# A change to a kernel

A Trainium2 kernel in raw Bass. Each change is traced through the code before it is run; then its result is given, and at the end why.

## The inputs

From the reference program:

~~~python
kernel_name = 'mk_xattn_seq_d4_seqx_r4_0947b1'
~~~

The reference program's inputs, by name, type and shape:

~~~text
x: float32 [4, 512, 256]
ctx_1024: float32 [4, 512, 256]
mask_BxSxS_ik0: int32 [4, 512, 512]
mask_BxSxS2_if1: int32 [4, 512, 512]
mask_BxSxS2_ik0: int32 [4, 512, 512]
L0_xattn_Wq1: float32 [16, 256, 16]
L0_xattn_Wk1: float32 [16, 256, 16]
L0_xattn_Wv1: float32 [16, 256, 16]
L0_xattn_Wq2: float32 [16, 256, 16]
L0_xattn_Wk2: float32 [16, 256, 16]
L0_xattn_Wv2: float32 [16, 256, 16]
L0_xattn_ln1_g: float32 [256]
L0_xattn_ln1_b: float32 [256]
L0_xattn_ln2_g: float32 [256]
L0_xattn_ln2_b: float32 [256]
L0_xattn_ln3_g: float32 [256]
L0_xattn_ln3_b: float32 [256]
L0_xattn_fc1_w: float32 [256, 256]
L0_xattn_fc1_b: float32 [256]
L0_xattn_fc2_w: float32 [256, 256]
L0_xattn_fc2_b: float32 [256]
L1_xattn_norm1_w: float32 [256]
L1_xattn_norm2_w: float32 [256]
L1_xattn_norm3_w: float32 [256]
L1_xattn_sa_wq: float32 [256, 256]
L1_xattn_sa_wk: float32 [256, 256]
L1_xattn_sa_wv: float32 [256, 256]
L1_xattn_sa_wo: float32 [256, 256]
L1_xattn_ca_wq: float32 [256, 256]
L1_xattn_ca_wk: float32 [256, 256]
L1_xattn_ca_wv: float32 [256, 256]
L1_xattn_ca_wo: float32 [256, 256]
L1_xattn_gate_w: float32 [8, 256]
L1_xattn_exp_w1: float32 [8, 1024, 256]
L1_xattn_exp_w2: float32 [8, 256, 1024]
L1_xattn_sh_w1: float32 [1024, 256]
L1_xattn_sh_w2: float32 [256, 1024]
L2_xattn_sa_wq: float32 [256, 256]
L2_xattn_sa_bq: float32 [256]
L2_xattn_sa_wk: float32 [256, 256]
L2_xattn_sa_bk: float32 [256]
L2_xattn_sa_wv: float32 [256, 256]
L2_xattn_sa_bv: float32 [256]
L2_xattn_sa_wo: float32 [256, 256]
L2_xattn_sa_bo: float32 [256]
L2_xattn_ca_wq: float32 [256, 256]
L2_xattn_ca_bq: float32 [256]
L2_xattn_ca_wk: float32 [256, 256]
L2_xattn_ca_bk: float32 [256]
L2_xattn_ca_wv: float32 [256, 256]
L2_xattn_ca_bv: float32 [256]
L2_xattn_ca_wo: float32 [256, 256]
L2_xattn_ca_bo: float32 [256]
L2_xattn_ff_w1: float32 [256, 1024]
L2_xattn_ff_b1: float32 [1024]
L2_xattn_ff_w2: float32 [1024, 256]
L2_xattn_ff_b2: float32 [256]
L2_xattn_ln1_g: float32 [256]
L2_xattn_ln1_b: float32 [256]
L2_xattn_ln2_g: float32 [256]
L2_xattn_ln2_b: float32 [256]
L2_xattn_ln3_g: float32 [256]
L2_xattn_ln3_b: float32 [256]
L3_xattn_Wq: float32 [256, 256]
L3_xattn_bq: float32 [256]
L3_xattn_Wk: float32 [256, 256]
L3_xattn_bk: float32 [256]
L3_xattn_Wv: float32 [256, 256]
L3_xattn_bv: float32 [256]
L3_xattn_gamma: float32 [256]
L3_xattn_beta: float32 [256]
~~~

## The kernel

This version passes the check below. Parts that the changes do not touch are left out, as marked.

~~~python
from contextlib import ExitStack
import concourse.bass as bass
from concourse import mybir
F32 = mybir.dt.float32
F32R = mybir.dt.float32r
BF16 = mybir.dt.bfloat16
I32 = mybir.dt.int32
U32 = mybir.dt.uint32
ALU = mybir.AluOpType
ACT = mybir.ActivationFunctionType
AX = mybir.AxisListType
B, S, D = 4, 512, 256
P = 128
KB = D // P
QT = S // P
NT = B * QT
E, HID = 8, 4 * D
HB = HID // P
SLOTS = 512
G = SLOTS // P
GS = 2 * G
BIG = float(2 ** 66)
# ... lines 23 to 26 left out
class Stage:
    def __init__(self, name, dk=16, causal=False, mask=None, length=False, kv="self", rms=False,
                 wo=False, bias=False, ln=True, eps=1e-5):
        self.name, self.dk, self.causal, self.mask, self.length = name, dk, causal, mask, length
# ... lines 31 to 35 left out
        self.halves = QT * self.couples
# ... lines 37 to 44 left out
ATT = [
    Stage("L0 self", causal=True, length=True),
    Stage("L0 cross", length=True, kv="mctx"),
    Stage("L1 self", mask=0, rms=True, wo=True, ln=False),
    Stage("L1 cross", mask=1, kv="ctx", rms=True, wo=True, ln=False),
    Stage("L2 self", mask=2, wo=True, bias=True),
    Stage("L2 cross", mask=1, kv="ctx", wo=True, bias=True),
# ... lines 52 to 56 left out
class Feed:
    def __init__(self, hb):
# ... lines 59 to 62 left out
        self.ahead = 2
FEED = {"f2": Feed(HB)}
ORDER = ["a0", "a1", "f0", "a2", "a3", "moe", "a4", "a5", "f2", "a6"]
BLOCKS = [["a0", "a1", "a2", "a3"], ["moe"], ["a4", "a5"], ["f2"], ["a6"]]
class Signal:
    def __init__(self, sem, per, unit=1, after=None):
        self.sem, self.per, self.unit, self.base = sem, per, unit, {}
        total = self.start = 1 if unit == 1 else 0
        for st in ORDER:
            self.base[st] = total
            total += (per.get(st, 0) * B + (after or {}).get(st, 0)) * unit
        self.total = total
    def at(self, st, b, k):
        b, off = b if isinstance(b, tuple) else (b, 0)
        per = self.per.get(st, 0) * self.unit
        return b * per + (self.base[st] + off * per + k * self.unit)
class Tally:
    def __init__(self, sem, unit=1):
        self.sem, self.unit, self.count, self.value = sem, unit, 0, {}
# ... lines 82 to 84 left out
    def at(self, *key):
        return self.sem, self.value.get(key, 0)
# ... lines 87 to 89 left out
def timetable(a):
    h, out = a.halves, []
# ... lines 92 to 95 left out
    for u in range(QT):
        out += [(u * h + 1, "oT", 0, u - 1), (u * h, "stack", 0, u + 3),
# ... lines 98 to 100 left out
    out += [(1, "maskld", 1, 0), (9, "maskcv", 1, 0),
            (10, "maskld", 1, 1), (14, "maskcv", 1, 1)]
# ... lines 103 to 108 left out
    out += [(9, "fx", -1, 0), (10, "fx", -1, 1), (13, "fh", -1, 0), (15, "fh", -1, 1)]
    out += [(18 + 2 * qt, "fy", -1, qt) for qt in range(QT)] + [(19 + 2 * qt, "fl", -1, qt) for qt in range(QT)]
    out += [(0, "wload", 0, 0), (1, "wscale", 0, 0), (2 * h + 3, "rawload", 0, 0)]
    return out
RAW = {"a0": "f0", "a2": "moe", "a4": "f2"}
def wanted(work, a, st, b):
    n = int(st[1:])
    return {"ot": a.wo, "y": a.wo, "ln": a.ln, "len": a.length, "qz": a.length, "pen": a.length, "maskld": a.mask is not None,
            "maskcv": a.mask is not None, "mT": a.mask is not None, "cnld": a.kv == "mctx",
            "c": a.kv == "mctx", "kvld": a.kv == "ctx", "tokens": a.rms or a.length, "norms": a.rms,
# ... lines 119 to 124 stand in the diff
    halves = ATT[int(stages[0][1:])].halves
    couples = halves // QT
    for j in range(4 * base - 6, 4 * end + 2):
        m, u = divmod(j, 4)
        def there(g):
            return base <= g // 4 < end
        beside = {}
        for st in stages:
            for t, work, ahead, n in timetable(ATT[int(st[1:])]):
                beside.setdefault(t, []).append((st, work, ahead, n))
        for h in range(halves):
            if there(j):
                yield ("ST", j, h)
            if there(j + 2):
                yield ("S", j + 2, h)
            if there(j):
                yield ("exp", j, h)
            for of, work, ahead, n in beside.get(u * halves + h, []):
                if work in ("oT", "stack", "split", "m", "mrows"):
                    if of == stages[0] and there(4 * m + n):
# ... lines 145 to 154 stand in the diff
                    yield ("PV", j, kb)
                if kb < 0 and there(j - 1):
                    yield ("PV", j - 1, QT - 1)
RINGED = {"x": "AD", "c": "AD", "q": "DD", "k": "DD", "V": "AA", "len": "AA", "m": "AA", "on": "DDDD",
          "ot": "AAAA", "y": "DDDD", "mT": "AAAA", "fx": "AD", "fh": "AA", "fy": "DDDD"}
def build(nc, io, ctx):
    def sb(name, shape, dt):
        return ctx.enter_context(nc.sbuf_tensor(name, shape, dt))
    def sem(name):
        return ctx.enter_context(nc.semaphore(name))
# ... lines 165 to 173 left out
    att = {f"a{n}": s for n, s in enumerate(ATT)}
    X = sb("X", [P, NT, D], F32)
# ... lines 176 to 223 left out
    c_hi = tally("c_hi")
    c_split = tally("c_split")
    c_stack = [tally(f"c_stack{n}", 16) for n in range(4)]
    c_mrows = [tally("c_mrows0", 16), tally("c_mrows1", 16)]
    c_keep = tally("c_keep")
    c_squares = tally("c_squares")
    c_sums = tally("c_sums")
    c_normed = tally("c_normed")
    c_cn = tally("c_cn", 16)
    c_cs = tally("c_cs")
    c_kv = tally("c_kv", 16)
    c_mask = tally("c_mask", 16)
    c_maskb = tally("c_maskb")
    c_swap = tally("c_swap", 16)
    c_selz = sem("c_selz")
    c_qz = tally("c_qz")
    c_pen = tally("c_pen")
    c_mean = tally("c_mean")
    c_root = tally("c_root")
    c_centred = tally("c_centred")
    c_done = tally("c_done")
    c_out = tally("c_out", 16)
    c_var = signal("c_var", feed=QT)
    c_rstd = signal("c_rstd", feed=QT)
    c_xh = signal("c_xh", feed=QT)
    c_xout = signal("c_xout", feed=QT)
# ... lines 250 to 299 left out
    m_sum = [sem(f"m_sum{b}") for b in range(B)]
    m_x = sem("m_x")
    spread_rows = nc.dram_tensor("moe_tokens", (NT * P, D), F32).ap()
    total = nc.dram_tensor("moe_total", ((NT + 2) * P, D), F32).ap()
    def tile(b, qt):
        return X[:, bass.ds(times(b, QT, qt), 1), :].rearrange("p o d -> p (o d)")
    x_done = {}
    def wait_x(eng, st, b):
        before = ORDER[ORDER.index(st) - 1]
        if st == "a0":
            eng.wait_ge(*((c_x0, 16) if type(b) is int and b == 0 else (c_x, 16)))
        elif before == "moe":
            eng.wait_ge(m_x, b + 1)
        elif before in FEED:
# ... lines 314 to 324 left out
    def gain(pool, st, b, qt, gamma, beta):
        pool.wait_ge(c_xh.sem, c_xh.at(st, b, qt + 1))
        pool.tensor_tensor(xh[:, qt % 2, :], xh[:, qt % 2, :], gamma, ALU.mult)
# ... lines 328 to 335 left out
    def centre(dve, st, b, qt):
# ... lines 337 to 339 left out
        dve.tensor_scalar(xh[:, r, :], y[:, r, :], mv[:, r, 0:1], rstd[:, r, :], ALU.subtract,
                          ALU.mult).then_inc(c_xh.sem, 1)
    def load_feed(sp, st):
        if st == "moe":
            sp.dma_start(raw[:, :], io["moew"][E:E + 1, :, :].rearrange("o p n -> (o p) n")).then_inc(c_raw, 16)
            return
        hb = D // P if st == "f0" else HB
        sp.dma_start(wcolf[:, 0:hb], io[f"{st}col"]).then_inc(c_rawb, 16)
        sp.dma_start(wrowf[:, :, :], io[f"{st}row"]).then_inc(c_rawb, 16)
        sp.dma_start(raw[:, 0:hb * P * 2 * KB], io[f"{st}w"]).then_inc(c_raw, 16)
    def attention_block(mem, stages):
        def sb(name, shape, dt):
            return mem.enter_context(nc.sbuf_tensor(f"{name}_{stages[0]}", shape, dt))
        base = sum(B * len(s) for s in BLOCKS[:BLOCKS.index(stages)] if s[0][0] == "a")
        units = {base + n: unit for n, unit in enumerate((st, b) for st in stages for b in range(B))}
        a0 = att[stages[0]]
        heads, slot, group, couples, halves = a0.heads, a0.slot, a0.per_group, a0.couples, a0.halves
        first, last = stages[0] == ORDER[0], stages[-1] == ORDER[-1]
        length = any(att[st].length for st in stages)
        masked = any(att[st].mask is not None for st in stages)
        number = sum(s[0][0] == "a" for s in BLOCKS[:BLOCKS.index(stages)])
        xs = sb("xs", [P, QT, D], F32)
        xT = sb("xT", [P, KB, S], F32)
        kvT = sb("kvT", [P, KB, S], F32)
        parts = sb("parts", [P, KB, 4, S], F32R)
        high, low = {"q": 1, "k": 2}, {"q": 0, "k": 3}
        stacks = sb("stacks", [P, GS, 2, S], F32R)
        Q, K = stacks[:, :, 0, :], stacks[:, :, 1, :]
        narrow = sb("narrow", [64, 2, S], F32R)
        mrow, fixed = narrow[0:8, :, :], narrow[32:64, :, :].bitcast(F32)
# ... lines 370 to 372 left out
        probT = sb("probT", [P, 2, group, S], F32)
        oT = sb("oT", [P, G, S], F32)
# ... lines 375 to 377 left out
        if masked:
            ints = sb("ints", [P, QT, D], F32)
            maski = ints[:, :, :].rearrange("p q d -> p (q d)").bitcast(I32).rearrange("p (q n) -> p q n", q=2)
            maskb = sb("maskb", [P, 2, QT, S], BF16)
# ... lines 382 to 392 left out
        x2T = xs[:, :, :].rearrange("p q d -> p (q d)").rearrange("p (k n) -> p k n", k=KB)
        hT = [o[:, :, :].rearrange("p r d -> p (r d)"), oTn[:, :, :, :].rearrange("p r k n -> p (r k n)")]
        block = mem.enter_context(nc.Block())
        work = list(schedule(stages, base))
        ring, turns = {}, []
        for kind, j, n in work:
# ... lines 399 to 402 left out
            elif kind in RINGED:
                ring[kind, j, n] = len(turns)
                by = "D" if kind == "V" and att[units[j][0]].bias else RINGED[kind][n]
# ... lines 406 to 411 left out
        def fresh(j):
            m = j // 4
            return length and not att[units[m][0]].length and att[units[m - 1][0]].length
        def stack_transfers(j):
            return 9 if att[units[j // 4][0]].length or fresh(j) else 7
        for kind, j, n in work:
# ... lines 418 to 422 left out
            if kind == "oT":
# ... lines 424 to 428 left out
            if kind == "stack":
                for _ in range(stack_transfers(j)):
                    c_stack[j % 4].mark(j)
            if kind == "mrows":
                for _ in range(2):
                    c_mrows[j % 2].mark(j)
            if kind == "tokens":
                a = att[units[j][0]]
                if a.length:
                    c_keep.mark(j)
                if a.kv == "mctx":
                    c_cs.mark(j)
                if a.rms:
                    c_squares.mark(j)
            if kind == "norms":
                c_sums.mark(j)
                c_normed.mark(j)
            if kind == "cnld":
                c_cn.mark(j)
            if kind == "kvld":
                c_kv.mark(j)
            if kind == "maskld":
                c_mask.mark(j, n)
            if kind == "maskcv":
                c_maskb.mark(j, n)
            if kind == "mT" and n == QT - 1:
                for _ in range(2):
                    c_swap.mark(j)
            if kind == "qz":
                c_qz.mark(j, n)
            if kind == "pen":
                c_pen.mark(j, n)
            if kind == "ln":
                c_mean.mark(j, n)
                c_root.mark(j, n)
                c_centred.mark(j, n)
                c_done.mark(j, n)
                x_done[(*units[j], n)] = c_done.at(j, n)
                if last and n == QT - 1:
                    c_out.mark(j)
            if kind == "fl":
                c_mean.mark("f0", j, n)
                c_root.mark("f0", j, n)
                c_centred.mark("f0", j, n)
                c_done.mark("f0", j, n)
                x_done["f0", units[j][1], n] = c_done.at("f0", j, n)
            if kind == "y" and not att[units[j][0]].ln:
                x_done[(*units[j], n)] = c_rD.at("y", j, n)
        def scores_bank(j, h):
            return SB[((j - 4 * base) * halves + h) % 2]
        def halves_before(j, h, n):
            return divmod(j * halves + h - n, halves)
# ... lines 481 to 488 stand in the diff
                sp.dma_start(wcol[:, k, :], io[f"col{n}"]).then_inc(c_w[k], 16)
                sp.dma_start(wrow[:, k, :, :], io[f"row{n}"]).then_inc(c_w[k], 16)
            def same(src, count):
                return src.unsqueeze(1).to_broadcast([src.shape[0], count, src.shape[1]])
            def stack(j):
                m, u = divmod(j, 4)
                blk = u // 2
                done = c_stack[j % 4].sem
                sp.wait_ge(*c_hi.at("k", m, blk))
                sp.wait_ge(*c_rD.at("k", m, blk))
                if j >= 4 * base + 4:
                    sp.wait_ge(*c_st.at(j - 4, halves - 1))
# ... lines 501 to 507 left out
                if att[units[m][0]].length:
# ... lines 509 to 523 left out
                                 mrow[4 * t:4 * t + 4, j % 2, :].bitcast(F32)).then_inc(done, 16)
            if first:
                tokens = io["x"].rearrange("b (q p) d -> p (b q) d", p=P)
                sp.dma_start(X[:, 0:QT, :], tokens[:, 0:QT, :]).then_inc(c_x0, 16)
                sp.dma_start(identf[:, :], io["identf"]).then_inc(c_first, 16)
                weights(0)
                for dst, name in ((identb, "identb"), (causal, "causal"), (iota, "iota"), (gw, "gw"),
                                  (iota8, "iota8"), (norm3, "norm3")):
                    sp.dma_start(dst[(slice(None),) * len(dst.shape)], io[name]).then_inc(c_const, 16)
                sp.dma_start(X[:, QT:NT, :], tokens[:, QT:NT, :]).then_inc(c_x, 16)
                weights(1)
# ... lines 535 to 543 stand in the diff
                         same(fixed[0:2, 1 if length else 0, :], GS)).then_inc(c_static, 16)
            sp.wait_ge(c_static, 48 * (number + 1))
            for kind, j, n in work:
                if kind == "stack":
                    stack(j)
                if kind == "mrows":
                    minimum_rows(j)
                if kind == "kvld":
                    _, b, _, _ = stage_of(j)
                    sp.wait_ge(*c_ring.at("V", j - 1, 1))
                    sp.dma_start(kvT[:, :, :], io["ctxT"][b:b + 1, :, :, :]
                                 .rearrange("o p k n -> (o p) k n")).then_inc(c_kv.sem, 16)
                if kind == "cnld":
                    _, b, _, _ = stage_of(j)
                    sp.wait_ge(*c_ring.at("c", j - 1, 1))
# ... lines 559 to 570 stand in the diff
                        sp.wait_ge(*c_stack[3].at(4 * j - 1))
                    for r in range(2):
                        sp.dma_start(maskS[64 * r:64 * r + 64, j % 2, :, :],
                                     maskT[64 - 64 * r:128 - 64 * r, j % 2, :, :]).then_inc(c_swap.sem, 16)
                if kind == "wload":
                    st, b, _, _ = stage_of(j)
                    before = ORDER[ORDER.index(st) - 1]
                    sp.wait_ge(*x_done[f"a{int(st[1:]) - 1}", B - 1, QT - 1])
                    weights(int(st[1:]) + 1)
                if kind == "rawload":
                    st, _, _, _ = stage_of(j)
                    if st == "a0":
                        sp.wait_ge(m_cleared, 32)
                    if st == "a2":
                        sp.wait_ge(*c_rD.at("fy", base + 7, QT - 1))
                    load_feed(sp, RAW[st])
                if kind == "ln" and last and n == QT - 1:
                    _, b, _, _ = stage_of(j)
                    for t in range(QT):
                        sp.wait_ge(*c_done.at(j, t))
                    sp.dma_start(io["out"][b:b + 1, :, :].rearrange("o (q p) d -> p (o q) d", p=P),
                                 X[:, b * QT:(b + 1) * QT, :]).then_inc(c_out.sem, 16)
# ... lines 593 to 595 left out
        def _(pool):
            def scale(n):
                a, k = ATT[n], n % 2
                wait_weights(pool, n)
                wq = wt[:, k, :, WQ:WK]
                pool.tensor_scalar(wq, wq, -a.dk ** -0.5, None, ALU.mult)
                pool.tensor_scalar(wcol[:, k, 0:KB], wcol[:, k, 0:KB], -a.dk ** -0.5, None, ALU.mult)
# ... lines 603 to 621 left out
            def first_query(j, blk):
# ... lines 623 to 627 left out
                pool.tensor_tensor(qz[:, blk, :, :], parts[:, blk, 1::-1, 0:1].bitcast(F32).to_broadcast([P, 2, 32]),
                                   selz[:, :].unsqueeze(1).to_broadcast([P, 2, 32]), ALU.mult).then_inc(c_qz.sem, 1)
            def lengths(j, blk):
# ... lines 631 to 633 left out
                pool.tensor_scalar(energy[:, blk, :], energy[:, blk, :], 0.0, -1.0, ALU.is_equal, ALU.mult)
# ... lines 635 to 646 left out
                pool.tensor_scalar(lens[:, blk, 2:3], lens[:, blk, 1:2], 0.0, BIG, ALU.mult, ALU.add)
                pool.drain()
                if j > base:
                    before = 4 * (j - 1) + 2 * blk + 1
                    pool.wait_ge(*c_stack[before % 4].at(before))
                pool.tensor_scalar(pen[:, blk, :], iota[0:8, :], lens[:, blk, 0:1], lens[:, blk, 2:3], ALU.is_ge, ALU.mult)\
                    .then_inc(c_pen.sem, 1)
            for kind, j, n in work:
# ... lines 655 to 658 left out
                if kind == "wscale":
                    st, _, _, _ = stage_of(j)
                    scale(int(st[1:]) + 1)
                if kind == "tokens":
                    st, b, a, _ = stage_of(j)
                    tiles = X[:, b * QT:(b + 1) * QT, :]
                    if a.rms:
# ... lines 666 to 668 left out
                        pool.tensor_tensor(xs[:, :, :], tiles, tiles, ALU.mult).then_inc(c_squares.sem, 1)
                    if a.kv == "mctx":
                        pool.wait_ge(*c_keep.at(j))
                        pool.wait_ge(*c_cn.at(j))
                        pool.tensor_tensor(cn[:, :, :], cn[:, :, :], keep[:, 1, b * QT:(b + 1) * QT].unsqueeze(2)
                                           .to_broadcast([P, QT, D]), ALU.mult).then_inc(c_cs.sem, 1)
                if kind == "norms":
                    st, b, a, _ = stage_of(j)
                    pool.wait_ge(*c_sums.at(j))
                    pool.tensor_tensor(rs4[:, :], ms[:, :], minus_half[:, :], ALU.pow)
                    pool.drain()
                    pool.tensor_tensor(xs[:, :, :], X[:, b * QT:(b + 1) * QT, :],
                                       rs4[:, :].unsqueeze(2).to_broadcast([P, QT, D]), ALU.mult)\
                        .then_inc(c_normed.sem, 1)
# ... lines 683 to 689 stand in the diff
                    r = n % 2
                    key = (j, n) if kind == "ln" else ("f0", j, n)
                    gamma, beta = (wrow[:, k, 2, :], wrow[:, k, 3, :]) if kind == "ln" else (wrowf[:, 1, :], wrowf[:, 2, :])
                    if kind == "fl" and j == base + 4 and n == 0:
                        pool.wait_ge(c_rawb, 32)
                    pool.wait_ge(*c_mean.at(*key))
                    pool.tensor_tensor(ve[:, r, :], mv[:, r, 1:2], eps_of[a.eps], ALU.add)
                    pool.drain()
                    pool.tensor_tensor(rstd[:, r, :], ve[:, r, :], minus_half[:, 0:1], ALU.pow)\
                        .then_inc(c_root.sem, 1)
                    pool.wait_ge(*c_centred.at(*key))
                    pool.tensor_tensor(xh[:, r, :], xh[:, r, :], gamma, ALU.mult)
# ... lines 702 to 704 left out
        def _(pe):
# ... lines 706 to 710 left out
            def key_scores(j, h):
                m, u = divmod(j, 4)
                _, _, a, _ = stage_of(m)
# ... lines 714 to 718 left out
                for e in range(2):
                    rows, g = a.place(u, 2 * p + e)
                    last = pe.matmul(scores_bank(j, h)[:, e, q0:S], K[rows, g, kb * P:(kb + 1) * P],
                                     Q[rows, g, q0:S], start=True, stop=not (a.causal or a.mask is not None))
                if not (a.causal or a.mask is not None):
                    last.then_inc(c_st.sem, 1)
            def key_penalties(j, h):
                m, u = divmod(j, 4)
                _, _, a, _ = stage_of(m)
                kb, _ = divmod(h, couples)
                q0 = a.since(kb)
                if a.mask is not None and u == 0 and h == 0:
                    pe.wait_ge(*c_rA.at("mT", m, QT - 1))
                    pe.wait_ge(*c_swap.at(m))
                for e in range(2):
# ... lines 734 to 736 left out
                    if a.mask is not None:
# ... lines 738 to 741 left out
                if a.causal or a.mask is not None:
                    last.then_inc(c_st.sem, 1)
            def query_scores(j, n):
                m, u = divmod(j, 4)
                _, _, a, _ = stage_of(m)
# ... lines 747 to 763 left out
            def outputs(j, kb):
                m, u = divmod(j, 4)
                _, _, a, _ = stage_of(m)
# ... lines 767 to 773 left out
                for x in range(group):
                    c = (u * group + x) * slot
                    last = pe.matmul(OB[x * slot:(x + 1) * slot, q0:S], V[:, m % 2, kb, c:c + slot],
                                     probT[:, kb % 2, x, q0:S], start=(kb == 0), stop=(kb == QT - 1))
# ... lines 778 to 782 left out
            for kind, j, n in work:
# ... lines 784 to 791 left out
                if kind not in RINGED:
                    continue
                bank_free(kind, j, n)
                out = bank(kind, j, n)
                if kind == "m":
# ... lines 797 to 801 left out
                    continue
                st, b, a, k = stage_of(j)
                if kind == "x":
# ... lines 805 to 809 left out
                    for qt in range(QT):
                        src = xs[:, qt, :] if a.rms else X[:, b * QT + qt, :]
# ... lines 812 to 839 left out
                if kind == "mT":
                    if n == 0:
                        pe.wait_ge(*c_maskb.at(j, 1))
                    for qt in range(QT):
                        last = pe.matmul(out[:, qt * P:(qt + 1) * P], maskb[:, j % 2, qt, n * P:(n + 1) * P],
# ... lines 845 to 852 left out
                if kind == "fx":
                    if n == 0:
                        pe.wait_ge(*c_done.at(j, QT - 1))
                    for qt in range(QT):
                        last = pe.transpose(out[:, qt * P:(qt + 1) * P], X[:, b * QT + qt, n * P:(n + 1) * P],
# ... lines 858 to 872 left out
                if kind == "on":
                    pe.wait_ge(*c_oT.at(4 * j + 3))
                    for g in range(G):
                        last = pe.transpose(out[:, g * P:(g + 1) * P], oT[:, g, n * P:(n + 1) * P], identf[:, :])
# ... lines 877 to 886 left out
                last.then_inc(c_ring.sem, 1)
        @block.scalar
        def _(act):
            if first:
                for s in (c_thigh, c_whigh, c_high):
                    act.sem_inc(s.sem, s.start)
            for kind, j, n in work:
                if kind == "exp":
                    m, u = divmod(j, 4)
                    _, _, a, _ = stage_of(m)
# ... lines 897 to 902 stand in the diff
                                   bias=0.0, scale=-1.0).then_inc(c_exp.sem, 1)
# ... lines 904 to 909 stand in the diff
                if kind == "m":
                    act.wait_ge(*c_ring.at("m", j, 0))
                    act.wait_ge(*c_mrows[j % 2].at(j - 2))
                    act.activation(mrow[:, j % 2, :], bank("m", j, 0)[0:8, :], ACT.Copy).then_inc(c_rA.sem, 1)
                if kind == "len":
                    act.wait_ge(*c_ring.at("len", j, n))
                    act.wait_ge(*c_pen.at(j - 1, n))
                    act.activation(energy[:, n, :], bank("len", j, n)[0:8, :], ACT.Copy).then_inc(c_rA.sem, 1)
                if kind == "fx" and n == 0:
                    act.wait_ge(*c_ring.at("fx", j, 0))
# ... lines 920 to 926 left out
                if kind not in ("x", "c", "q", "k", "V", "mT", "ot"):
                    continue
                st, b, a, k = stage_of(j)
# ... lines 930 to 940 left out
                if kind in ("q", "k"):
# ... lines 942 to 945 left out
                    if j > base:
# ... lines 947 to 950 left out
                if kind == "V" and not a.bias:
                    if j == base and n == 0:
# ... lines 953 to 967 left out
        def _(dve):
            def moments_of(n):
                r = n % 2
                dve.drain()
                dve.bn_stats(bn[:, r, :], y[:, r, :])
                dve.drain()
                dve.bn_aggr(mv[:, r, :], bn[:, r, :]).then_inc(c_mean.sem, 1)
            if first:
                for s in (c_var, c_xh, c_tlow, c_wlow, c_low, c_hD):
                    dve.sem_inc(s.sem, s.start)
                dve.memset(selz[:, :], 0.0)
                dve.drain()
# ... lines 980 to 985 stand in the diff
                    m, u = divmod(j, 4)
                    _, _, a, _ = stage_of(m)
                    qt, p = divmod(n, couples)
                    w = a.width(qt)
                    if a.mask is not None and u == 0 and n == 0:
                        dve.wait_ge(*c_maskb.at(m, 1))
                    for e in range(2):
                        out = negm[:, j % 3, qt, 2 * p + e:2 * p + e + 1]
                        sc = bank("S", j, n, e)[:, 0:w]
                        dve.wait_ge(*c_ring.at("S", j, n, e))
                        if a.mask is None:
                            least = dve.tensor_reduce(out, sc, AX.X, ALU.min)
                        else:
                            least = dve.tensor_tensor_reduce(sc, sc, maskb[:, m % 2, qt, :], 1.0, BIG * 2, ALU.add,
                                                             ALU.min, out)
                        least.then_inc(c_rD.sem, 1)
                if kind == "split":
# ... lines 1003 to 1005 left out
                    dve.tensor_scalar(mx[:, j % 2, :, 0:8:apart], negm[:, j % 3, :, :], -1.0, None, ALU.mult)
                    dve.drain()
                    dve.scalar_tensor_tensor(out=mx[:, j % 2, :, 1:8:apart], in0=negm[:, j % 3, :, :], scalar=-1.0,
                                             in1=mx[:, j % 2, :, 0:8:apart].bitcast(F32), op0=ALU.mult,
                                             op1=ALU.subtract).then_inc(c_split.sem, 1)
                if kind not in ("tokens", "norms", "x", "c", "q", "k", "V", "on", "y", "ln", "fx", "fy", "fl"):
                    continue
                st, b, a, k = stage_of(j)
                which = int(st[1:])
                if kind == "tokens" and a.length:
                    wait_x(dve, st, b)
                    dve.tensor_reduce(amax[:, which, :], X[:, b * QT:(b + 1) * QT, :], AX.X, ALU.max,
# ... lines 1018 to 1020 left out
                                      ALU.is_gt).then_inc(c_keep.sem, 1)
                if kind == "norms":
                    dve.wait_ge(*c_squares.at(j))
                    dve.tensor_reduce(ss[:, :], xs[:, :, :], AX.X, ALU.add)
                    dve.drain()
                    dve.tensor_scalar(ms[:, :], ss[:, :], 1.0 / D, 1e-5, ALU.mult, ALU.add).then_inc(c_sums.sem, 1)
                if kind == "x" and n == 1:
                    dve.wait_ge(*c_ring.at("x", j, 1))
                    if a.rms:
                        dve.wait_ge(c_ready, which + 1)
                        dve.tensor_scalar(xT[:, 1, :], bank("x", j, 1)[:, :], wcol[:, k, 5:6], None,
# ... lines 1032 to 1037 stand in the diff
                if kind in ("q", "k"):
                    col = n + (KB if kind == "k" else 0)
                    if n == 0 and kind == "q":
                        dve.wait_ge(c_ready, which + 1)
                    dve.wait_ge(*c_hi.at(kind, j, n))
                    dve.scalar_tensor_tensor(
                        out=parts[:, n, low[kind], :], in0=bank(kind, j, n)[:, :],
                        scalar=wcol[:, k, col:col + 1], in1=parts[:, n, high[kind], :].bitcast(F32),
                        op0=ALU.add, op1=ALU.subtract).then_inc(c_rD.sem, 1)
                if kind == "V" and a.bias:
                    if j == base and n == 0:
# ... lines 1049 to 1055 left out
                if kind == "on":
# ... lines 1057 to 1064 left out
                    if a.length:
                        dve.scalar_tensor_tensor(out=given, in0=view[:, :, 0:a.dk],
                                                 scalar=keep[:, which, b * QT + n:b * QT + n + 1], in1=share,
                                                 op0=ALU.mult, op1=ALU.mult).then_inc(c_rD.sem, 1)
                    else:
                        dve.tensor_tensor(given, view[:, :, 0:a.dk], share, ALU.mult).then_inc(c_rD.sem, 1)
# ... lines 1071 to 1087 left out
                if kind == "fy":
# ... lines 1089 to 1094 left out
                    dve.scalar_tensor_tensor(out=y[:, n % 2, :], in0=junk[:, :],
                                             scalar=keep[:, 0, b * QT + n:b * QT + n + 1], in1=tile(b, n),
                                             op0=ALU.mult, op1=ALU.add)
                    moments_of(n)
                if kind in ("ln", "fl"):
# ... lines 1100 to 1103 left out
                    dve.tensor_scalar(xh[:, r, :], y[:, r, :], mv[:, r, 0:1], rstd[:, r, :], ALU.subtract,
                                      ALU.mult).then_inc(c_centred.sem, 1)
    def feed_block(mem, stages):
        st = stages[0]
        f = FEED[st]
        def sb(name, shape, dt):
            return mem.enter_context(nc.sbuf_tensor(f"{name}_{st}", shape, dt))
        tokens = sb("tokens", [P, 2, KB, B * S], F32R)
# ... lines 1112 to 1125 left out
        def _(pool):
# ... lines 1127 to 1133 left out
        def _(pe):
            for b in range(B):
                for kb in range(KB):
                    j = b * KB + kb
                    if j == 0:
                        wait_x(pe, st, B - 1)
                    if j >= 4:
                        pe.wait_ge(c_tlow.sem, c_tlow.at(st, 0, j - 3))
                    for qt in range(QT):
                        last = pe.transpose(RING[j % 4][:, qt * P:(qt + 1) * P],
                                            X[:, b * QT + qt, kb * P:(kb + 1) * P], identf[:, :])
                    last.then_inc(c_turned.sem, 1)
            pe.wait_ge(c_tlow.sem, c_tlow.at(st, 0, QT * KB))
            for m in range(f.blocks + f.ahead):
# ... lines 1148 to 1159 left out
                i = m - f.ahead
# ... lines 1161 to 1173 left out
        def _(act):
            act.wait_ge(c_rawb, 64)
            wait_x(act, st, B - 1)
# ... lines 1177 to 1192 left out
        def _(dve):
            def add(unit):
                for t in range(QT):
# ... lines 1196 to 1199 left out
                    dve.tensor_tensor(y[:, t % 2, :], junk[:, :], X[:, n, :], ALU.add)
# ... lines 1201 to 1206 left out
            wait_x(dve, st, B - 1)
            for j in range(QT * KB):
                b, kb = j // KB, j % KB
                dve.wait_ge(c_thigh.sem, c_thigh.at(st, 0, j + 1))
                dve.scalar_tensor_tensor(
                    out=tokens[:, 1, kb, b * S:(b + 1) * S], in0=RING[j % 4],
                    scalar=1.0, in1=tokens[:, 0, kb, b * S:(b + 1) * S].bitcast(F32),
                    op0=ALU.mult, op1=ALU.subtract).then_inc(c_tlow.sem, 1)
# ... lines 1215 to 1219 left out
            for m in range(f.blocks):
# ... lines 1221 to 1223 left out
                i = m - f.ahead + 1
# ... lines 1225 to 1227 left out
    def routed_block(mem):
# ... lines 1229 to 1235 left out
        tokens = sb("tokens", [P, 2, KB, B * S], F32R)
# ... lines 1237 to 1250 left out
        expert_i = sb("expert_i", [P, TILES], I32)
# ... lines 1252 to 1255 left out
        lanes, count_i = y[:, 1, 0:P], y[:, 1, P:2 * P].bitcast(I32)
# ... lines 1257 to 1263 left out
        placei = free[:, 128:128 + 6 * NT].bitcast(I32).rearrange("p (k t) -> p k t", k=3)
# ... lines 1265 to 1271 left out
        def xs(b):
            return area[:, b * QT * D:(b + 1) * QT * D].rearrange("p (q d) -> p q d", q=QT)
# ... lines 1274 to 1297 left out
        TURN = RING[3]
        rank = TURN[:, 0:P].rearrange("p (n e) -> p n e", e=E)
        sums = TURN[:, P:2 * P].rearrange("p (n e) -> p n e", e=E)
        inverse = TURN[:, 2 * P:2 * P + 2 * HALVES]
        RANK_AT, INVERSE_AT, ROWS_AT = 6, 15, 1
        @block.sync
        def _(sp):
            for b in range(B):
                sp.wait_ge(m_xs, b + 1)
                sp.dma_start(spread_rows[b * QT * P:(b + 1) * QT * P, :].rearrange("(q p) d -> p q d", p=P), xs(b))\
                    .then_inc(m_store, 16)
            sp.wait_ge(m_tiles, 1)
            for i in range(TILES):
                e = sp.value_load(expert_i[0:1, i:i + 1], min_val=0, max_val=E)
                for c in range(4):
                    sp.wait_ge(m_wlow, 4 * i + c + 1)
# ... lines 1314 to 1322 stand in the diff
                pool.wait_ge(m_mean, b + 1)
                pool.tensor_tensor(rs4[:, :], ms[:, :], minus_half[:, :], ALU.pow)
                pool.drain()
                pool.tensor_tensor(xs(b), X[:, b * QT:(b + 1) * QT, :],
                                   rs4[:, :].unsqueeze(2).to_broadcast([P, QT, D]), ALU.mult).then_inc(m_xs, 1)
            pool.memset(ones, 1.0)
            pool.iota(count_i, pattern=[[1, P]], base=0, channel_multiplier=0)
            pool.drain()
            pool.tensor_copy(lanes, count_i)
            pool.drain()
            pool.iota(count_i[:, 0:NT], pattern=[[P, NT]], base=1, channel_multiplier=1)
            pool.iota(count_i[:, NT:NT + 2], pattern=[[P, 2]], base=NT * P + 1, channel_multiplier=1)
# ... lines 1335 to 1345 left out
            def scatter(i):
# ... lines 1347 to 1351 left out
                for j in range(2):
                    pool.indirect_dma_start(
                        out=total[:, :], in_=scaled(i, j), in_offset=None, compute_op=ALU.add,
# ... lines 1355 to 1368 left out
        def _(pe):
            def logits(b):
# ... lines 1371 to 1379 left out
                if b == B - 1:
# ... lines 1381 to 1448 left out
            def ranks():
# ... lines 1450 to 1453 left out
                pe.matmul(sums, ones, member[:, 2, :, :], start=True, stop=True).then_inc(m_rank, 1)
            def inverses(k):
                pe.wait_ge(m_onehot, k + 1)
                _, _, lane, pair = onehot(k)
# ... lines 1458 to 1461 left out
            for b in range(B):
                for kb in range(KB):
# ... lines 1464 to 1468 left out
                    for qt in range(QT):
                        last = pe.transpose(RING[j % 4][:, qt * P:(qt + 1) * P], xs(b)[:, qt, kb * P:(kb + 1) * P],
# ... lines 1471 to 1474 left out
            logits(B - 1)
# ... lines 1476 to 1489 left out
        def _(act):
# ... lines 1491 to 1507 left out
            wait_x(act, "moe", B - 1)
            for j in range(QT * KB):
                b, kb = j // KB, j % KB
                if kb == 0:
                    for n in (0, 1) if b == 0 else (b + 1,) if b + 1 < QT else ():
                        act.activation(xs(n), X[:, n * QT:(n + 1) * QT, :], ACT.Square).then_inc(m_square, 1)
# ... lines 1514 to 1539 left out
        def _(dve):
# ... lines 1541 to 1545 left out
            def mean_square(b):
                dve.drain()
                dve.wait_ge(m_square, b + 1)
                dve.tensor_reduce(ss[:, :], xs(b), AX.X, ALU.add)
# ... lines 1550 to 1552 left out
                dve.tensor_scalar(ms[:, :], ss[:, :], 1.0 / D, 1e-5, ALU.mult, ALU.add).then_inc(m_mean, 1)
            def add(unit):
                for t in range(QT):
                    n = unit * QT + t
                    dve.wait_ge(m_unit, n + 1)
                    dve.tensor_tensor(X[:, n, :], unit_out(t), X[:, n, :], ALU.add).then_inc(m_added, 1)
# ... lines 1559 to 1572 left out
            def members():
# ... lines 1574 to 1576 left out
                for c in range(2):
                    dve.tensor_tensor(member[:, c, :, :], iota8[:, :].unsqueeze(1).to_broadcast([P, NT, E]),
                                      chosen[:, c, :].unsqueeze(2).to_broadcast([P, NT, E]), ALU.is_equal)
# ... lines 1580 to 1582 left out
            def gates():
# ... lines 1584 to 1588 left out
                dve.tensor_tensor(gate[:, 1, :], gap[:, 1, :], gate[:, 0, :], ALU.mult)
            def extents():
                dve.wait_ge(m_rank, 1)
                dve.tensor_reduce(many[:, :], sums.rearrange("p n e -> p e n"), AX.X, ALU.add)
                dve.tensor_scalar(spans[:, 2, :], iota8[:, :], float(SL), None, ALU.mult)
# ... lines 1594 to 1597 left out
                dve.tensor_reduce(spans[:, 0, :], grid[:, 0:E, :], AX.X, ALU.add)
                dve.drain()
                dve.tensor_tensor(grid[:, 0:E, :], upto[:, :, :], spans[:, 0, :].unsqueeze(1).to_broadcast([P, E, E]),
                                  ALU.mult)
                dve.drain()
                dve.tensor_reduce(spans[:, 1, :], grid[:, 0:E, :], AX.X, ALU.add)
            def experts():
# ... lines 1605 to 1609 left out
                dve.tensor_reduce(expert_f[:, :], grid[:, :, :], AX.X, ALU.add)
                dve.tensor_scalar(spans[:, 2, :], spans[:, 2, :], float(SL), None, ALU.mult)
                dve.drain()
                dve.tensor_copy(expert_i[:, :], expert_f[:, :]).then_inc(m_tiles, 1)
            def places():
                dve.tensor_tensor(lg[:, :, :], rank, spans[:, 2, :].unsqueeze(1).to_broadcast([P, NT, E]), ALU.add)
                dve.drain()
                for c in range(2):
                    dve.tensor_tensor(member[:, c, :, :], member[:, c, :, :], lg[:, :, :], ALU.mult)
                dve.drain()
                for c in range(2):
                    dve.tensor_reduce(place[:, c, :], member[:, c, :, :], AX.X, ALU.add)
# ... lines 1622 to 1629 left out
            def onehots(k):
                c, n = divmod(k * QT, NT)
                number, weight, lane, _ = onehot(k)
# ... lines 1633 to 1638 left out
                dve.tensor_tensor(weight, lanes[:, 0:HALVES].unsqueeze(1).to_broadcast([P, QT, HALVES]),
                                  high.to_broadcast([P, QT, HALVES]), ALU.is_equal)
                dve.tensor_tensor(lane, lanes.unsqueeze(1).to_broadcast([P, QT, P]),
                                  low.to_broadcast([P, QT, P]), ALU.is_equal)
                dve.drain()
                dve.tensor_tensor(number, weight, token_no[:, n:n + QT].unsqueeze(2).to_broadcast([P, QT, HALVES]),
                                  ALU.mult)
                dve.drain()
                dve.tensor_tensor(weight, weight, gate[:, c, n:n + QT].unsqueeze(2).to_broadcast([P, QT, HALVES]),
                                  ALU.mult).then_inc(m_onehot, 1)
            def addresses():
# ... lines 1650 to 1652 left out
                for j in range(2):
                    dve.tensor_scalar(lost[:, 0, j:HALVES:2], inverse[:, j:HALVES:2], 0.0, spare[:, j:j + 1],
                                      ALU.is_equal, ALU.mult)
# ... lines 1656 to 1685 left out
            wait_x(dve, "moe", B - 1)
            mean_square(0)
            for j in range(QT * KB):
                b, kb = j // KB, j % KB
                if kb == 0 and b + 1 < B:
                    mean_square(b + 1)
                dve.wait_ge(m_thigh, j + 1)
                dve.scalar_tensor_tensor(
                    out=tokens[:, 1, kb, b * S:(b + 1) * S], in0=RING[j % 4], scalar=norm3[:, kb:kb + 1],
                    in1=tokens[:, 0, kb, b * S:(b + 1) * S].bitcast(F32), op0=ALU.mult, op1=ALU.subtract)\
# ... lines 1696 to 1700 left out
            for s in range(STEPS):
# ... lines 1702 to 1705 left out
                if 0 <= nxt < TILES:
                    wlow(nxt, at)
                    if at == ROWS_AT:
                        dve.wait_ge(m_rowhigh, (nxt + 1) * KB)
                        for kb in range(KB):
                            dve.scalar_tensor_tensor(
                                out=rowsT[:, nxt % 2, 1, kb, :], in0=TURN[:, kb * SL:(kb + 1) * SL],
                                scalar=norm3[:, kb:kb + 1], in1=rowsT[:, nxt % 2, 0, kb, :].bitcast(F32),
                                op0=ALU.mult, op1=ALU.subtract).then_inc(m_rowlow, 1)
                if s < SHARED:
                    route(s)
# ... lines 1717 to 1726 stand in the diff
                feed_block(mem, stages)
            elif stages[0] == "moe":
                routed_block(mem)
            else:
                attention_block(mem, stages)
def kernel(**inputs):
    import ml_dtypes
    import numpy as np
    import concourse.bacc as bacc
    from concourse.bass_utils import run_bass_kernel_spmd
# ... lines 1737 to 1759 left out
    arrays = {"x": v["x"], "ctx": v["ctx_1024"],
              "ctxT": v["ctx_1024"].transpose(0, 2, 1).reshape(B, KB, P, S).transpose(0, 2, 1, 3),
              "mask0": v["mask_BxSxS_ik0"], "mask1": v["mask_BxSxS2_if1"], "mask2": v["mask_BxSxS2_ik0"]}
    for n, (wq, wk, wv, wo, bq, bk, bv, bo, g, be, nw) in enumerate(ws):
# ... lines 1764 to 1766 left out
    for st, w1, b1, w2, b2, g, be in (
            ("f0", v[L0 + "fc1_w"].T, v[L0 + "fc1_b"], v[L0 + "fc2_w"].T, v[L0 + "fc2_b"],
             v[L0 + "ln3_g"], v[L0 + "ln3_b"]),
            ("f2", v[L2 + "ff_w1"], v[L2 + "ff_b1"], v[L2 + "ff_w2"], v[L2 + "ff_b2"],
             v[L2 + "ln3_g"], v[L2 + "ln3_b"])):
# ... lines 1772 to 1781 left out
    arrays["causal"] = np.where(p[None, :] > p[:, None], BIG, 0.0).astype(bf16)
# ... lines 1783 to 1789 left out
        which = column // dk % 4
# ... lines 1791 to 1793 left out
    io = {name: nc.dram_tensor(f"in_{name}", a.shape, mybir.dt.from_np(a.dtype), kind="ExternalInput").ap()
          for name, a in arrays.items()}
    io["out"] = nc.dram_tensor("out", (B, S, D), F32, kind="ExternalOutput").ap()
    with ExitStack() as ctx:
        build(nc, io, ctx)
    r = run_bass_kernel_spmd(nc, [{f"in_{name}": a for name, a in arrays.items()}], core_ids=[0])
    return r.results[0]["out"]
~~~

## The check

Each version is built for the chip and then run in the instruction-level simulator with its race detector on. The run must end, and the outputs must be finite and agree with the reference within bounds. A version can fail by a data race, a semaphore race, a deadlock, NaN or inf, wrong values, a read of memory that it has not written, or a refusal by the build. The simulator fills memory that was never written with NaN and refuses most reads of bytes that still belong to an earlier tile.

## Change 1, to the kernel above

~~~diff
--- before.py
+++ after.py
@@ -119,6 +119,7 @@
             "fx": n == 1, "fh": n == 1, "fy": n == 1, "fl": n == 1,
             "wload": b == 1 and 1 <= n < len(ATT) - 1, "wscale": b == 2 and n < len(ATT) - 1,
             "rawload": b == 2 and st in RAW}.get(work, True)
+FIRST = [(0, "x", 0), (0, "x", 1), (1, "c", 0), (1, "c", 1), (2, "q", 0), (3, "k", 0)]
 def schedule(stages, base):
     units = [(st, b) for st in stages for b in range(B)]
     end = base + len(units)
@@ -145,10 +146,17 @@
                         yield (work, 4 * m + n, 0)
                     continue
                 k = m + ahead
+                if k == base + 1 and (work, n) in [entry[1:] for entry in FIRST] and ahead == 2:
+                    continue
                 if base <= k < end:
                     st, b = units[k - base]
                     if st == of and wanted(work, ATT[int(st[1:])], st, b):
                         yield (work, k, n)
+            if m == base and len(units) > 1:
+                a = ATT[int(units[1][0][1:])]
+                for t, work, n in FIRST:
+                    if u * halves + h == t * halves // 8 and wanted(work, a, *units[1]):
+                        yield (work, base + 1, n)
             kb = h // couples - 1
             if h % couples == 0:
                 if kb >= 0 and there(j):
@@ -481,8 +489,22 @@
         def stage_of(m):
             st, b = units[m]
             return st, b, att[st], int(st[1:]) % 2
+        routed = stages[0] == "a4"
+        def sums(b):
+            return probT[:, :, :, :].rearrange("p a g n -> p (a g n)")[:, b * QT * D:(b + 1) * QT * D]\
+                .rearrange("p (q d) -> p q d", q=QT)
+        early = oT[:, :, :].rearrange("p g n -> p (g n)")[:, 0:2 * S].bitcast(I32).rearrange("p (q n) -> p q n", q=2)
+        def mask_half(j, n):
+            return early if routed and j == base and n == 1 else maski
         @block.sync
         def _(sp):
+            def mask_load(j, n):
+                _, b, a, _ = stage_of(j)
+                sp.dma_start(mask_half(j, n)[:, :, :], io[f"mask{a.mask}"][b:b + 1, n * 2 * P:(n + 1) * 2 * P, :]
+                             .rearrange("o (q p) n -> p (o q) n", p=P)).then_inc(c_mask.sem, 16)
+            def sum_load(b):
+                sp.dma_start(sums(b), total[b * QT * P:(b + 1) * QT * P, :].rearrange("(q p) d -> p q d", p=P))\
+                    .then_inc(m_sum[b], 16)
             def weights(n):
                 k = n % 2
                 sp.dma_start(wt[:, k, :, :], io[f"w{n}"]).then_inc(c_w[k], 16)
@@ -535,9 +557,16 @@
                 sp.wait_ge(m_zero, 1)
                 sp.dma_start(total[0:NT * P, :].rearrange("(p n) d -> p (n d)", p=P), raw[:, :]).then_inc(m_cleared, 16)
                 sp.dma_start(total[NT * P:(NT + 2) * P, :].rearrange("(p n) d -> p (n d)", p=P), raw[:, 0:2 * D])                    .then_inc(m_cleared, 16)
+            if routed:
+                sum_load(0)
+                for n in range(2):
+                    mask_load(base, n)
             sp.wait_ge(c_fixed, number + 1)
             sp.dma_start(stacks[ROW_HIGH:P:4, :, :, :].rearrange("p g a n -> p (g a) n").bitcast(F32),
                          same(fixed[0:32, 0, :], 2 * GS)).then_inc(c_static, 16)
+            if routed:
+                for b in range(1, B):
+                    sum_load(b)
             sp.wait_ge(c_static, 48 * number + 16)
             sp.dma_start(stacks[ROW_HIGH:P:32, :, 1, :].bitcast(F32), same(fixed[0:4, 1, :], GS)).then_inc(c_static, 16)
             sp.dma_start(stacks[ROW_PEN:P:64, :, 0, :].bitcast(F32),
@@ -559,12 +588,12 @@
                     sp.dma_start(cn[:, :, :], io["ctx"][b:b + 1, :, :]
                                  .rearrange("o (q p) d -> p (o q) d", p=P)).then_inc(c_cn.sem, 16)
                 if kind == "maskld":
-                    _, b, a, _ = stage_of(j)
+                    if routed and j == base:
+                        continue
                     sp.wait_ge(*c_maskb.at(*((j, 0) if n else (j - 1, 1))))
                     if n == 0 and fresh(4 * j):
                         sp.wait_ge(*c_ring.at("c", j - 1, 1))
-                    sp.dma_start(maski[:, :, :], io[f"mask{a.mask}"][b:b + 1, n * 2 * P:(n + 1) * 2 * P, :]
-                                 .rearrange("o (q p) n -> p (o q) n", p=P)).then_inc(c_mask.sem, 16)
+                    mask_load(j, n)
                 if kind == "mT" and n == QT - 1:
                     sp.wait_ge(*c_rA.at("mT", j, n))
                     if fresh(4 * j):
@@ -683,7 +712,7 @@
                 if kind == "maskcv":
                     pool.wait_ge(*c_mask.at(j, n))
                     pool.wait_ge(*c_rD.at("S", 4 * (j - 2) + 3, halves - 1, 1))
-                    pool.tensor_scalar(maskb[:, j % 2, 2 * n:2 * n + 2, :], maski[:, :, :], 0.0, BIG, ALU.is_equal, ALU.mult)\
+                    pool.tensor_scalar(maskb[:, j % 2, 2 * n:2 * n + 2, :], mask_half(j, n)[:, :, :], 0.0, BIG, ALU.is_equal, ALU.mult)\
                         .then_inc(c_maskb.sem, 1)
                 if kind in ("ln", "fl"):
                     st, b, a, k = stage_of(j)
@@ -897,6 +926,8 @@
                     kb, p = divmod(n, couples)
                     q0 = a.since(kb)
                     act.wait_ge(*c_st.at(j, n))
+                    if routed and j == 4 * base and n == 0:
+                        act.wait_ge(m_x, B)
                     if p == 0:
                         act.wait_ge(*c_pv.at(*divmod(4 * j + kb - 2, 4)))
                     act.activation(probT[:, kb % 2, 2 * p:2 * p + 2, q0:S], scores_bank(j, n)[:, :, q0:S], ACT.Exp,
@@ -904,6 +935,8 @@
                 if kind == "oT":
                     m, u = divmod(j, 4)
                     act.wait_ge(*c_pv.at(j, QT - 1))
+                    if routed and j == 4 * base:
+                        act.wait_ge(*c_maskb.at(base, 1))
                     if u == 0:
                         act.wait_ge(*c_ring.at("on", m - 1, QT - 1))
                     act.activation(oT[:, u, :], OB[:, :], ACT.Copy).then_inc(c_oT.sem, 1)
@@ -980,6 +1013,12 @@
                 dve.wait_ge(c_first, 16)
                 dve.tensor_reduce(selz[:, 0:8], identf[:, :].rearrange("p (n d) -> p n d", d=16), AX.X, ALU.add)\
                     .then_inc(c_selz, 1)
+            def add_sums(b):
+                dve.wait_ge(m_sum[b], 16)
+                dve.tensor_tensor(X[:, b * QT:(b + 1) * QT, :], X[:, b * QT:(b + 1) * QT, :], sums(b), ALU.add)\
+                    .then_inc(m_x, 1)
+            if routed:
+                add_sums(0)
             dve.memset(mx[:, :, :, :].bitcast(F32), 0.0)
             for kind, j, n in work:
                 if kind == "S":
@@ -1032,6 +1071,9 @@
                                           ALU.mult).then_inc(c_rD.sem, 1)
                     else:
                         dve.tensor_copy(xT[:, 1, :], bank("x", j, 1)[:, :]).then_inc(c_rD.sem, 1)
+                    if routed and j == base:
+                        for n in range(1, B):
+                            add_sums(n)
                 if kind == "c" and n == 1:
                     dve.wait_ge(*c_ring.at("c", j, 1))
                     dve.tensor_copy(kvT[:, 1, :], bank("c", j, 1)[:, :]).then_inc(c_rD.sem, 1)
@@ -1314,9 +1356,6 @@
                     sp.dma_start(raw[:, quarter(c)], io["moew"][bass.ds(e, 1), :, quarter(c)]
                                  .rearrange("o p n -> (o p) n")).then_inc(m_raw[c], 16)
             sp.wait_ge(m_scatter, 32 * TILES)
-            for b in range(B):
-                sp.dma_start(xs(b), total[b * QT * P:(b + 1) * QT * P, :].rearrange("(q p) d -> p q d", p=P))\
-                    .then_inc(m_sum[b], 16)
         @block.gpsimd
         def _(pool):
             for b in range(B):
@@ -1717,10 +1756,6 @@
                 u = s - 2 - HB + 1
                 if u >= 0 and u % HB == 0 and u // HB < QT:
                     add(u // HB)
-            for b in range(B):
-                dve.wait_ge(m_sum[b], 16)
-                dve.tensor_tensor(X[:, b * QT:(b + 1) * QT, :], X[:, b * QT:(b + 1) * QT, :], xs(b), ALU.add)\
-                    .then_inc(m_x, 1)
     for stages in BLOCKS:
         with ExitStack() as mem:
             if stages[0] in FEED:
~~~

### Trace

1. The hunks, in order.
- `FIRST` names six work entries: x0, x1, c0, c1, q0, k0.
- `schedule` skips those entries for unit `base + 1` when `ahead == 2`, and emits them in unit `base` at `t * halves // 8`. This touches every attention block.
- New helpers: `routed` (block a4/a5), `sums(b)` as a view of `probT`, `early` as an I32 view of `oT`, `mask_half`, `mask_load` (on `c_mask.sem`) and `sum_load` (on `m_sum[b]`).
- SP prologue: `sum_load(0)`, then `mask_load(base, 0)` and `mask_load(base, 1)`. After the first `c_static` DMA come `sum_load(1..3)`.
- The SP `maskld` branch skips `j == base` when routed.
- Pool `maskcv` reads `mask_half(j, n)`.
- ACT: exp at `4 * base` waits `m_x` for 4, and oT at `4 * base` waits `c_maskb.at(base, 1)`.
- DVE: `add_sums(0)` before the loop, `add_sums(1..3)` after x1 of `base`.
- The routed block loses its final loads into `xs(b)` and its DVE adds.

2. View sizes. `S = 512`, `D = 256`, `QT = 4`, `B = 4`. A sum slice is `QT * D = 1024` fp32 per partition, so four need 4096. `probT` is `[P, 2, group, S]`, which holds 1024 × `group`, so `group` must be 4. With dk 16 and `SLOTS = 512` in `G = 4` groups of 128, four slots of 32 rows make one group, if slot is 32 (that line is left out). `early` takes `2 * S = 1024` words of `oT`'s 2048, shaped `[2, 512]`, the same as one half of `maski`. No new allocation appears. The operands are fp32 or int32 in SBUF, read by VectorE and GpSimd, so nothing is illegal there.

3. Are the `total` rows complete before `sum_load` reads them? The routed block's SP still ends on `sp.wait_ge(m_scatter, 32 * TILES)`, and the new loads follow it on the same sequencer. Each slice has its own semaphore, `m_sum[b]`, waited at 16. That ordering is a full-count wait on one DMA, so it holds.

4. Does anything overwrite `probT` before DVE has read the sums? The first writer is exp at `j = 4 * base`, `n = 0`, now behind `act.wait_ge(m_x, B)`. `m_x` rises by 1 per add and reaches 4 only after `add_sums(3)`, and later exps follow on ACT. PE reads `probT` only after exp. Closed by that wait.

5. Can that wait hang? DVE runs `add_sums(0)` first, `m_x` = 1. x of `base` needs `m_x >= 1`, so PE can turn unit `base`; DVE x1 then runs `add_sums(1..3)`. These need SP's later loads, which sit behind `c_fixed`, an increment not printed here but already demanded at that place by the old code. x1 of `base` is listed in a unit before `base`, ahead of exp `4 * base`. No cycle shows. The inner `for n in range(1, B)` rebinds `n` to 3, yet `kind` is "x" and the later printed tests of that trip require other kinds, so it does no harm.

6. Does ACT overwrite `early` while the mask conversion reads it? `early` covers `oT[:, 0, :]` and `oT[:, 1, :]`. The first write is oT at `4 * base`, `u = 0`, behind `c_maskb.at(base, 1)`, which Pool posts after reading `early`. u = 1 comes later on ACT. And `maski` for `(base + 1, 0)` still waits `c_maskb.at(j - 1, 1)`, which covers the conversion of `(base, 0)` too. Both views are safe on the write side.

7. Are the mask bytes there when Pool reads them? Before the change, the SP `maskld` for `n = 1` waited on `c_maskb.at(j, 0)`, and for `n = 0` on `c_maskb.at(j - 1, 1)`. Pool posts `c_maskb` only after `pool.wait_ge(*c_mask.at(j, n))`, so never more than one transfer was outstanding on `c_mask`. The new prologue is
`for n in range(2): mask_load(base, n)`
with no wait between the trips, and each ends in `.then_inc(c_mask.sem, 16)`. `c_mask = tally("c_mask", 16)` is one semaphore, not one per half.

8. Numbers. a2 and a3 make 8 masked units, 16 loads, so `c_mask` stands at 256 on entry if the tally adds 16 per mark (its `mark` body is left out). The marks still run in work order: `(base, 0)` gives 272 and `(base, 1)` gives 288. Pool at `maskcv` `(16, 0)` waits for 272. The two DMAs in flight each add up to 16 single increments. With 8 engines done on each, the semaphore reads 272 while half of `maski` has not landed. The Trainium skill's page on DMA says just this: with two DMAs sharing a semaphore, the wait for the first can pass through early engine completions of the second, and one semaphore per in-flight slot is needed. The same page says completion is not FIFO for an issuing engine, so being on SP's queue does not order these two increments.

9. Does another wait on Pool cover it? The `maskcv` branch has only one more wait, on `c_rD` for `S` at `4 * (j - 2) + 3`. For `j = base` that unit is not in this block, so `Tally.at` falls back to its default of 0 if `c_rD` is such a tally, and in any case S of an earlier unit says nothing of this DMA. SP's waits on `c_fixed` and `c_static` come after both issues and concern other work. `add_sums(0)` waits on `m_sum[0]`, another transfer. Nothing separates the two increments from the wait at 272, so different increments can meet it. The second wait, 288, is sound, since it needs both in full.

10. Contrast within the code: `c_stack`, `c_swap` and `c_const` also take several DMAs, and the printed stack and swap waits use the value after the whole set of marks. Unlike these, the split wait on `c_mask` has an intermediate value.

11. The rescheduling. x0 and x1 of `base + 1` move from unit `base - 1` to times 0 of unit `base`, and, where `halves` is 8, q0 to 2 and k0 to 3. All engines walk the same `work`, and ring turns are formed from it, so order agrees. `stack` for `4 * base + 4` comes at `u = 1`, after k0. In a self block "c" is filtered by `wanted`. The timetable lines that place q1, k1 and V are left out, so their relation to the moved x cannot be checked.

12. Weighing. Views, lifetimes and hang freedom close on printed waits. The two unseparated loads on `c_mask`, with Pool waiting on the value between them, remain open on every schedule as an ordering fault; the detector should meet it at the first mask conversion of a4. Stale mask data would be its effect, but the semaphore race is expected to be reported first.

Verdict before the run: it fails with a semaphore race (chance of passing: 6 in 100).

### Result

The version failed with a semaphore race.

~~~text
SemaphoreRace: Pool (I-23261) waits for semaphore $132 c_mask >= 272, which can be met by SP (I-22758) (incremented it to 272) and also by SP (I-22759) (incremented it to 288): on hardware the wait may pass after either.
~~~

## Trying a fix

Step 8 found this: SP's two prologue loads are I-22758, counted to 272, and I-22759, counted to 288; Pool's I-23261 waits on c_mask for 272. A repair can make the first base conversion wait for both loads, keeping them early.

~~~diff
--- before.py
+++ after.py
@@ -711,5 +711,5 @@
                         .then_inc(c_normed.sem, 1)
                 if kind == "maskcv":
-                    pool.wait_ge(*c_mask.at(j, n))
+                    pool.wait_ge(*c_mask.at(j, 1 if routed and j == base else n))
                     pool.wait_ge(*c_rD.at("S", 4 * (j - 2) + 3, halves - 1, 1))
                     pool.tensor_scalar(maskb[:, j % 2, 2 * n:2 * n + 2, :], mask_half(j, n)[:, :, :], 0.0, BIG, ALU.is_equal, ALU.mult)\
~~~

Both conversions of the first a4 unit now wait for 288, which needs both transfers in full. The load counted to 304 follows c_maskb at (base, 1), so it is ordered after that wait. SP issues both loads before any wait on Pool's conversions, so no cycle arises, and no count or allocation changes. The remaining risk is a second fault in the moved x, q and k work, whose waits are partly left out. Chance of passing: 84 in 100.

The patched version passed the check.

The run confirms that waiting for both loads removes the semaphore race and that the rest of the change met no further fault in the simulator; the patched version was not run on a chip. It cures the fault with more order than needed: the conversion of `(base, 0)` now also waits for the load of `(base, 1)`, an overlap given up. A separate semaphore for that load would keep it. The moved `x`, `q` and `k` work was not tested alone.

## Why change 1 failed

Rule, from the Trainium skill's DMA page: of two DMAs in flight on one semaphore, the later one's early engine completions can fill the earlier one's count, so a value between their increments proves neither complete.

Before the change, the `maskld` branch waited on `c_maskb.at(j, 0)` or `c_maskb.at(j - 1, 1)` before each load, which left one outstanding.

On a chip, Pool may convert parts of `maski` that have not landed. Not run.

The trace in hindsight. Steps 7 and 8 decided it, and their numbers hold, with `base` = 16.

Step 2 is false in "the same as one half of `maski`": `maski` is 4 × 256 = 1024 words, viewed as [2, 512], so `early` equals all of it, which is half of one mask.

Step 9's fallback "to its default of 0" is a guess: 4 × 14 + 3 = 59 belongs to a unit of the preceding attention block, and its mark lines are left out. The conclusion does not depend on it.

Step 2's slot of 32 and step 5's `c_fixed` increment rest on left-out lines. The patched version kept the rescheduling of step 11 and passed, so the simulator found no fault in it; the waits that protect it are still partly unseen.

To carry over. When loads that were paced one at a time are hoisted into a prologue and issued back to back, check whether they share a semaphore on which some wait asks for a value between their increments.
